# A change to a kernel

A Trainium2 kernel in raw Bass. Each change is traced through the code before it is run; then its result is given, and at the end why.

## The inputs

From the reference program:

~~~python
kernel_name = 'mk_gps_d2_gnn_r32_fb1e00'
~~~

The reference program's inputs, by name, type and shape:

~~~text
x: float32 [625, 512]
src: int32 [10000]
dst: int32 [10000]
L0_gnn_t0: float32 [1]
L0_gnn_mw1_0: float32 [512, 1024]
L0_gnn_mb1_0: float32 [1024]
L0_gnn_mlg_0: float32 [1024]
L0_gnn_mlb_0: float32 [1024]
L0_gnn_mw2_0: float32 [1024, 512]
L0_gnn_mb2_0: float32 [512]
L0_gnn_t1: float32 [1]
L0_gnn_mw1_1: float32 [512, 1024]
L0_gnn_mb1_1: float32 [1024]
L0_gnn_mlg_1: float32 [1024]
L0_gnn_mlb_1: float32 [1024]
L0_gnn_mw2_1: float32 [1024, 512]
L0_gnn_mb2_1: float32 [512]
L0_gnn_t2: float32 [1]
L0_gnn_mw1_2: float32 [512, 1024]
L0_gnn_mb1_2: float32 [1024]
L0_gnn_mlg_2: float32 [1024]
L0_gnn_mlb_2: float32 [1024]
L0_gnn_mw2_2: float32 [1024, 512]
L0_gnn_mb2_2: float32 [512]
L0_gnn_lng_1: float32 [512]
L0_gnn_lnb_1: float32 [512]
L0_gnn_lng_2: float32 [512]
L0_gnn_lnb_2: float32 [512]
L0_gnn_cw: float32 [1536, 512]
L0_gnn_cb: float32 [512]
L0_mix_qkv_w: float32 [512, 1536]
L0_mix_qkv_b: float32 [1536]
L0_mix_ln_g: float32 [512]
L0_mix_ln_b: float32 [512]
L0_mix_out_w: float32 [512, 512]
L0_mix_out_b: float32 [512]
L0_ffn_Wg: float32 [512, 8]
L0_ffn_W1: float32 [8, 512, 64]
L0_ffn_b1: float32 [8, 64]
L0_ffn_W2: float32 [8, 64, 512]
L0_ffn_b2: float32 [8, 512]
L1_gnn_W_e: float32 [8, 512, 64]
L1_gnn_W_r: float32 [8, 512, 64]
L1_gnn_a: float32 [8, 320]
L1_mix_W_qkv: float32 [1536, 512]
L1_mix_b_qkv: float32 [1536]
L1_mix_W_out: float32 [512, 512]
L1_mix_b_out: float32 [512]
L1_ffn_Wg: float32 [512, 8]
L1_ffn_bg: float32 [8]
L1_ffn_W1: float32 [8, 512, 64]
L1_ffn_b1: float32 [8, 64]
L1_ffn_W2: float32 [8, 64, 512]
L1_ffn_b2: float32 [8, 512]
L1_ffn_Ws1: float32 [512, 64]
L1_ffn_bs1: float32 [64]
L1_ffn_Ws2: float32 [64, 512]
L1_ffn_bs2: float32 [512]
~~~

## The kernel

This version passes the check below. Parts that the changes do not touch are left out, as marked.

~~~python
from contextlib import ExitStack
import concourse.bass as bass
from concourse import mybir
F32 = mybir.dt.float32
F16 = mybir.dt.float16
F32R = mybir.dt.float32r
I32 = mybir.dt.int32
U32 = mybir.dt.uint32
ALU = mybir.AluOpType
ACT = mybir.ActivationFunctionType
AX_X = mybir.AxisListType.X
RMAX = bass.bass_isa.ReduceOp.max
N, E, D = 625, 10000, 512
P = 125
NT = N // P
ET = E // P
KC = D // 128
HID = 2 * D
HC = HID // 128
# ... lines 20 to 26 stand in the diff
HALF = 2 * ((N + 3) // 4)
PACK = 4096.0
CHUNKS = [(0, 3), (3, 6), (6, 10)]
LAG = 3
NO_EDGE = -1e30
# ... lines 32 to 34 left out
WIDE = 96
# ... lines 36 to 43 left out
def offsets(parts):
    at, out = 0, {}
    for name, n in parts:
        out[name] = (at, n)
        at += n
# ... lines 49 to 54 stand in the diff
        jobs += [(("qk", i), "dve"), (("v", i), "dve")]
    for l in range(LAYERS):
        for j in range(KC):
            jobs += [(("den", l, j), "dve"), (("num", l, j), "dve")]
        if l == 0:
# ... lines 60 to 66 left out
    jobs += [(("xnT", 1, i), "act") for i in range(NT)]
    jobs += [(("f0", i), "dve") for i in range(NT)]
    jobs += lagged(lambda i: [(("f0T", i), "act")], lambda i: [(("f0o", i), "dve")])
    jobs += [(("xnT", 2, i), "act") for i in range(NT)]
    jobs += [(("hre", i), "dve") for i in range(NT)]
    jobs += [(("hrT", i), "act") for i in range(NT)]
    for j in range(KC):
        jobs += [(("kT", j), "act"), (("qT", j), "act")]
    jobs += [(("v1", i), "dve") for i in range(NT)]
    jobs += [(("kn", j), "act") for j in range(KC)]
    jobs += [(("ctx",), "dve")]
    jobs += [(("oT", j), "act") for j in range(KC)]
    jobs += [(("y1", i), "dve") for i in range(NT)]
# ... lines 80 to 86 left out
    jobs += [(("xnT", 3, i), "act") for i in range(NT)]
# ... lines 88 to 94 left out
            if 0 <= i - n < NT:
                out += step(i - n) or []
    return out
class PsumRing:
    SLOTS = 4
# ... lines 100 to 115 stand in the diff
        last_matmul.then_inc(self.filled_sem, 1)
    def wait_filled(self, eng, name):
        eng.wait_ge(self.filled_sem, self.place[name] + 1)
        return self.slot(name)
    def emptied(self, last_read, name):
        last_read.then_inc(self.emptied_sem[self.nth[self.place[name]][0]], 1)
    def wait_emptied(self, eng, name):
        who, n = self.nth[self.place[name]]
        eng.wait_ge(self.emptied_sem[who], n)
class Steps:
    def __init__(self, eng, sem):
        self.eng, self.sem, self.n = eng, sem, 0
    def did(self, ins):
        ins.then_inc(self.sem, 1)
        self.n += 1
        return self.n
    def wait(self, n=None):
        self.eng.wait_ge(self.sem, self.n if n is None else n)
def build_gps(nc, a, out):
    with ExitStack() as ctx:
        with nc.sbuf_tensor("arena", [128, ARENA], F32) as arena:
            pass
        rounded = {}
        for at, end, name in ((0, 13824, None), (13824, 18944, "ex_low"), (18944, 29184, None),
                              (29184, 34304, "high_0"), (34304, 39424, "high_1"),
                              (39424, ARENA, None)):
            rounded[name] = ctx.enter_context(
                nc.sbuf_tensor(name or f"beneath_{at}", [128, end - at], F32R))
        def sb(name, shape, dt=F32):
            return ctx.enter_context(nc.sbuf_tensor(name, shape, dt))
        signals = {}
        def sig(name):
            if name not in signals:
                signals[name] = ctx.enter_context(nc.semaphore(name))
            return signals[name]
        ps = ctx.enter_context(nc.psum_tensor("ps", [128, 4096], F32))
        ring = PsumRing([ps[:, 1024 * s:1024 * (s + 1)] for s in range(4)], sig("psum_filled"),
                        {"act": sig("scalar_emptied"), "dve": sig("vector_emptied")})
# ... lines 154 to 158 left out
        ident = sb("ident", [128, 128])
        cols = sb("cols", [128, COL_LEN])
        srci = sb("srci", [P, ET], I32)
        dsti = sb("dsti", [P, ET], I32)
# ... lines 163 to 166 left out
        small = sb("small", [128, 64 * 16])
        xn = sb("xn", [P, NT, D])
        xnT = sb("xnT", [128, KC, N])
        def view(at, *shape, parts=128):
            n = 1
            for s in shape:
                n *= s
            v = arena[0:parts, at:at + n]
            if len(shape) == 2:
                v = v.rearrange("p (a b) -> p a b", a=shape[0])
            if len(shape) == 3:
                v = v.rearrange("p (a b c) -> p a b c", a=shape[0], b=shape[1])
            return v
# ... lines 180 to 185 left out
        def col(name, k, lo=0, hi=128):
            at = COL_AT[name][0] + k
            return cols[lo:hi, at:at + 1]
        def row(name, parts=P, lo=0, n=None):
            at, full = ROW_AT[name]
# ... lines 191 to 218 left out
        iota16z = view(35000, 256, parts=P).bitcast(F16)
        srcf = view(35300, ET, parts=P)
        dstf = view(35380, ET, parts=P)
        pairf = view(35460, ET, parts=P)
        dstm = view(36200, ET, parts=P)
        dstw = view(36280, ET, parts=P)
        above = view(36360, ET, parts=P)
# ... lines 226 to 249 left out
        wer = view(5000, KC, 2 * D)
        ar = view(9096, 4, D, parts=P)
        hr = view(11144, NT * TABLE, parts=P).rearrange("p (i c) -> p i c", i=NT)
        hea = view(13784, NT * H * (HD + 1) + WIDE - HD - 1, parts=P)
# ... lines 254 to 264 stand in the diff
        qT = view(0, KC, N)
        v1 = xn[:, :, :]
        wo1 = view(5000, KC, D)
        ctxb = view(2500, KC, 128)
        oT = view(27840, KC, N)
        v1r = view(3100, D, parts=P)
        b1or = view(3700, D, parts=P)
        DT = N * H
        pt = [view(18916 + DT * s, DT, parts=P) for s in range(2)]
# ... lines 274 to 279 stand in the diff
        f1r = view(4996, WX, parts=P)
        g1 = view(13824, NT, WX + 1, parts=P)
        g1T = view(16824, 2, 640)
        mv = sm(0, NT, 2)
        rstd = sm(1, NT)
        nrm2 = small[0:P, 256:336]
        rn = small[0:P, 336:416]
        tn = small[0:P, 416:496]
        pw = small[0:P, 496:536].rearrange("p (i h) -> p i h", i=NT)
        zt = small[0:P, 536:541]
        zmax = small[:, 543:544]
        zall = small[:, 541:542]
        zneg = small[:, 542:543]
        minus_half = small[0:P, 960:1024]
        lg8 = small[0:P, 544:584].rearrange("p (i h) -> p i h", i=NT)
        top8 = small[0:P, 584:624].rearrange("p (i h) -> p i h", i=NT)
        idx8 = small[0:P, 624:664].bitcast(U32).rearrange("p (i h) -> p i h", i=NT)
        idf8 = small[0:P, 664:704].rearrange("p (i h) -> p i h", i=NT)
        p12 = small[0:P, 704:724].rearrange("p (k i) -> p k i", k=4)
        io8 = small[0:P, 724:732]
# ... lines 300 to 307 stand in the diff
        block = ctx.enter_context(nc.Block())
        @block.sync
        def _(sp):
            def load(dst, src, name):
# ... lines 312 to 314 left out
            load(srci[:, :], a["src"].rearrange("(p t) -> p t", t=ET), "edges_loaded")
            load(dsti[:, :], a["dst"].rearrange("(p t) -> p t", t=ET), "edges_loaded")
# ... lines 317 to 323 left out
            for i in range(NT):
                load(pairs_by_src[i].rearrange("p (h d) -> p h d", h=H),
                     fill.unsqueeze(1).to_broadcast([P, H, N]), "pairs_filled")
# ... lines 327 to 363 left out
            for i in range(NT):
                sp.wait_ge(sig("table_ready"), i + 1)
                load(table[P * i:P * (i + 1), :], hr[:, i, :], "table_stored")
            load(wo1, w("w_outT"), "wo1_loaded")
            sp.wait_ge(sig("scattered"), 16 * ET)
            ring.wait_emptied(sp, ("y1", NT - 1))
# ... lines 370 to 383 left out
        def _(pool):
            st = Steps(pool, sig("pool_step"))
            st.did(pool.iota(iotai, pattern=[[1, N]], base=0, channel_multiplier=0,
                             allow_small_or_imprecise_dtypes=True))
            st.did(pool.memset(ident[:, :], 0.0))
            st.wait()
            pool.affine_select(out=ident[:, :], in_=ident[:, :], compare_op=ALU.not_equal, fill=1.0,
                               base=0, pattern=[[-1, 128]],
                               channel_multiplier=1).then_inc(sig("ident_ready"), 1)
            pool.memset(fill, NO_EDGE).then_inc(sig("fill_ready"), 1)
            pool.memset(twos[:, :], 2.0).then_inc(sig("ones_ready"), 1)
            pool.iota(io8, pattern=[[1, H]], base=0, channel_multiplier=0,
                      allow_small_or_imprecise_dtypes=True).then_inc(sig("ones_ready"), 1)
# ... lines 397 to 409 left out
            def leave_exm_low(l):
                for i in range(NT):
                    pool.wait_ge(sig("exm_high"), NT * l + i + 1)
                    pool.tensor_tensor(exm_low[:, i, :], exm[:, i, :],
                                       high[l][:, 1, i, :].bitcast(F32), ALU.subtract)\
# ... lines 415 to 417 left out
            for i in range(NT):
# ... lines 419 to 421 left out
                pool.tensor_scalar(ex[:, i, :], exm[:, i, :], tcol[0:P, 0:1], None, ALU.mult)\
                    .then_inc(sig("messages_ready"), 1)
            largest_exponent(0)
            for i in range(NT):
                pool.wait_ge(sig("ex_ready"), i + 1)
                pool.tensor_tensor(exm[:, i, :], exm[:, i, :], ex[:, i, :], ALU.mult)\
                    .then_inc(sig("exm_ready"), 1)
                pool.wait_ge(sig("exm_ready"), i + 1)
                pool.tensor_tensor(ex_low[:, i, :], ex[:, i, :], high[0][:, 0, i, :].bitcast(F32),
                                   ALU.subtract).then_inc(sig("ex_low_ready"), 1)
# ... lines 432 to 436 left out
            for i in range(NT):
# ... lines 438 to 440 left out
                st.did(pool.tensor_tensor(k3[:, i, :], k3[:, i, :], qk[:, i, D:], ALU.mult))
                st.wait()
                pool.tensor_tensor(k3[:, i, :], k3[:, i, :], qk[:, i, D:], ALU.mult)\
                    .then_inc(sig("k_cubed"), 1)
            rsqrt_ln(NT)
            for l in range(LAYERS):
                lagged(lambda i: rsqrt_ln(), lambda i: None, lambda i: rsqrt_ln() if l else None)
                if l + 1 < LAYERS:
# ... lines 449 to 454 stand in the diff
                pool.indirect_dma_start(
                    out=gs[:, k, :], out_offset=None, in_=table,
                    in_offset=bass.IndirectOffsetOnAxis(ap=ix[:, 3 * k:3 * k + 1], axis=0)
                ).then_inc(sig(f"gathered_{k}"), 16)
                pool.indirect_dma_start(
                    out=gd[:, k, :], out_offset=None, in_=table,
                    in_offset=bass.IndirectOffsetOnAxis(ap=ix[:, 3 * k + 1:3 * k + 2], axis=0)
                ).then_inc(sig(f"gathered_{k}"), 16)
            def scatter(k):
                pool.indirect_dma_start(
                    out=pairs, out_offset=bass.IndirectOffsetOnAxis(
                        ap=ix[:, 3 * k + 2:3 * k + 3], axis=0),
                    in_=sc[:, k, :], in_offset=None).then_inc(sig("scattered"), 16)
            for k in range(GATHERS):
# ... lines 469 to 494 stand in the diff
        @block.tensor
        def _(pe):
            mm = pe.matmul
            def turn(name, src_of, widths, at_of=None):
                slot = ring.claim(pe, name)
                for k, n in enumerate(widths):
                    at = at_of(k)
                    src = src_of(k)
                    rows = src.shape[0]
                    last = pe.transpose(slot[0:n, at:at + rows], src, ident[0:rows, 0:rows])
                ring.filled(last)
            def product(slot, m, lhsT_of, rhs_of, ks, n, extra=None):
                for lo in range(0, n, 512):
                    hi = min(lo + 512, n)
                    for k in range(ks):
                        last = mm(slot[0:m, lo:hi], lhsT_of(k), rhs_of(k)[:, lo:hi],
                                  start=(k == 0), stop=(k == ks - 1))
                return last
# ... lines 513 to 515 left out
            for n, (lo, hi) in enumerate(CHUNKS):
                if n:
                    pe.wait_ge(sig("raw_copied"), n)
                for i in range(NT):
                    mm(ps[0:P, 512 * i:512 * i + HALF], iota16z[:, 0:P], iota16z[:, 0:HALF],
                       start=True, stop=False, skip_group_check=True)
                with pe.Fori(lo, hi) as it:
                    for k in range(ONE_HOTS):
                        pe.wait_ge(sig("one_hots_ready"), it * (2 * ONE_HOTS) + 2 * (k + 1))
                        for i in range(NT):
                            last = mm(ps[0:P, 512 * i:512 * i + HALF],
# ... lines 527 to 529 left out
                        last.then_inc(sig("one_hots_used"), 1)
# ... lines 531 to 539 left out
            for i in range(NT):
                ring.wait_emptied(pe, ("xnT", 0, i))
# ... lines 542 to 547 left out
            def mix0():
# ... lines 549 to 551 left out
                for h in range(H):
                    at = head_at(h)
                    for i in range(NT):
                        v0 = (HD + 1) * (H * i + h)
                        last = mm(slot[:, at:at + WIDE], kf[:, i, 128 * h:128 * (h + 1)],
# ... lines 557 to 563 left out
                def attend(i):
# ... lines 565 to 567 left out
                    for h in range(H):
                        at = head_at(h)
                        last = mm(slot[0:P, at:at + WIDE], qfT[:, i % 2, P * h:P * (h + 1)],
# ... lines 571 to 583 left out
            for l in range(LAYERS):
# ... lines 585 to 588 left out
                for j in range(KC):
                    for n, (name, low) in enumerate((("den", ex_low), ("num", exm_low))):
                        slot = ring.claim(pe, (name, l, j))
                        for b in range(2):
                            for part in (high[l][:, n], low):
                                for i in range(NT):
                                    last = mm(slot[:, 512 * b:512 * b + HALF],
# ... lines 596 to 627 left out
                for i in range(NT):
                    slot = ring.claim(pe, ("cw", l, i))
                    ring.wait_emptied(pe, ("yT", l, i))
                    ring.filled(product(slot, P, nodes(xlT, i), lambda k: cw[:, k, :], KC, D))
            turn_xn(1)
            pe.wait_ge(sig("f0_loaded"), 64)
            for i in range(NT):
                slot = ring.claim(pe, ("f0", i))
                ring.wait_emptied(pe, ("xnT", 1, i))
                ring.filled(product(slot, P, nodes(xnT, i), lambda k: f0w1[:, k, :], KC, WP))
# ... lines 638 to 641 left out
            def out_f0(i):
                slot = ring.claim(pe, ("f0o", i))
                ring.wait_emptied(pe, ("f0T", i))
                for k in range(KC):
                    mm(slot[0:P, 0:D], fT[:, i % 2, P * k:P * (k + 1)], f0w2[:, k, :],
                       start=(k == 0), stop=False)
                ring.filled(mm(slot[0:P, 0:D], twos[:, :], f0b2, start=False, stop=True))
# ... lines 649 to 651 left out
            for i in range(NT):
                slot = ring.claim(pe, ("hre", i))
                ring.wait_emptied(pe, ("xnT", 2, i))
                ring.filled(product(slot, P, nodes(xnT, i), lambda k: wer[:, k, :], KC, 2 * D))
            for i in range(NT):
# ... lines 657 to 675 stand in the diff
            for j in range(KC):
                for i in range(NT):
                    last = mm(slot[:, 128 * j:128 * (j + 1)], kn[:, i, 128 * j:128 * (j + 1)],
# ... lines 679 to 694 stand in the diff
                if i < NT:
                    slot = ring.claim(pe, ("pair", i, h))
                    ring.filled(product(slot, P, lambda k: hrTs[:, h, P * i:P * (i + 1)],
                                        lambda k: hrT[:, h // 2, :], 1, N))
                if g < LAG:
# ... lines 700 to 702 left out
                turn(("exT", i, h), lambda k: S[:, h, P * k:P * (k + 1)], [P] * NT,
                     lambda k: 128 * k)
                if h == H - 1:
                    slot = ring.claim(pe, ("att", i))
                    for h in range(H):
                        ring.wait_emptied(pe, ("exT", i, h))
                        at = head_at(h)
                        for k in range(NT):
                            v0 = (HD + 1) * (H * k + h)
                            last = mm(slot[0:P, at:at + WIDE], exTh[:, h, P * k:P * (k + 1)],
                                      hea[:, v0:v0 + WIDE], start=(k == 0), stop=(k == NT - 1),
                                      skip_group_check=True)
                    ring.filled(last)
            turn_xn(3)
            pe.wait_ge(sig("f1_loaded"), 64)
            for i in range(NT):
                slot = ring.claim(pe, ("f1", i))
                ring.wait_emptied(pe, ("xnT", 3, i))
                ring.filled(product(slot, P, nodes(xnT, i), lambda k: f1w[:, k, :], KC, WP))
# ... lines 722 to 726 left out
            def out_f1(i):
                slot = ring.claim(pe, ("f1o", i))
# ... lines 729 to 736 left out
        def _(act):
# ... lines 738 to 747 left out
            def exponentials(l):
                act.wait_ge(sig("zneg_ready"), l + 1)
                for i in range(NT):
                    act.activation(high[l][:, 0, i, :], ex[:, i, :], ACT.Exp,
                                   bias=zneg[0:P, :]).then_inc(sig("ex_high"), 1)
# ... lines 753 to 759 left out
            def copy_counts(n):
# ... lines 761 to 763 left out
                act.activation(raw, ps[0:P, 0:512 * NT].rearrange("p (i n) -> p i n", i=NT)
                               [:, :, 0:HALF], ACT.Copy).then_inc(sig("raw_copied"), 1)
# ... lines 766 to 770 left out
            for i in range(NT):
                ring.wait_emptied(act, ("qk", i))
                act.activation(th[:, i, :], qk[:, i, :], ACT.Square).then_inc(sig("squares"), 1)
                act.activation(k3[:, i, :], qk[:, i, D:], ACT.Abs).then_inc(sig("k_abs"), 1)
# ... lines 775 to 777 left out
            def halves_tanh(s):
                for i in range(NT):
# ... lines 780 to 783 left out
                    act.activation(t, t, ACT.Tanh, scale=20.0).then_inc(sig("tanh_done"), 1)
# ... lines 785 to 808 left out
            for i in range(NT):
                act.wait_ge(sig("q_powers"), i + 1)
                act.activation(q2[:, i, :], q2[:, i, :], ACT.Exp).then_inc(sig("q_feats"), 1)
# ... lines 812 to 820 left out
            def mo_turned(i):
# ... lines 822 to 824 left out
                for k in range(KC):
                    last = act.activation(moT[:, i % 2, P * k:P * (k + 1)],
                                          slot[:, P * k:P * (k + 1)], ACT.Identity,
                                          scale=col("ln_g", k), bias=col("ln_b", k))
                ring.emptied(last, ("moT", i))
            act.wait_ge(sig("cols_loaded"), 32)
            lagged(q_turned, lambda i: None, mo_turned)
            for l in range(LAYERS):
                for i in range(NT):
                    slot = ring.wait_filled(act, ("gT", l, i))
                    for k in range(HC):
                        at = four_to_bank(k)
                        last = act.activation(gT[:, k, P * i:P * (i + 1)], slot[:, at:at + P],
                                              ACT.Relu, scale=col(f"mlg_{l}", k),
                                              bias=col(f"mlb_{l}", k))
                    ring.emptied(last, ("gT", l, i))
# ... lines 841 to 846 left out
            act.activation(p12[:, 0, :], p12[:, 1, :], ACT.Exp).then_inc(sig("f0_exp"), 1)
# ... lines 848 to 854 left out
                slot = ring.wait_filled(act, ("f0T", i))
                ring.emptied(copy(fT[:, i % 2, :], slot[:, 0:KC * P]), ("f0T", i))
            xn_turned(2)
            for i in range(NT):
# ... lines 859 to 868 stand in the diff
                    ring.emptied(act.activation(ek[:, j, :], slot[:, 0:N], ACT.Identity,
                                                bias=col("k_b", j)), ("kT", j))
                    slot = ring.wait_filled(act, ("qT", j))
                    ring.emptied(act.activation(qT[:, j, :], slot[:, 0:N], ACT.Identity,
                                                bias=col("q_b", j)), ("qT", j))
            def k_exponentials():
                for j in range(KC):
                    act.wait_ge(sig("kmax_ready"), j + 1)
                    act.activation(ek[:, j, :], ek[:, j, :], ACT.Exp, bias=kmax[:, j:j + 1],
                                   accum_out=ksum[:, j:j + 1]).then_inc(sig("ek_ready"), 1)
            def k_natural():
                ring.wait_emptied(act, ("v1", NT - 1))
                for j in range(KC):
                    slot = ring.wait_filled(act, ("kn", j))
                    ring.emptied(copy(kn[:, :, 128 * j:128 * (j + 1)],
                                      slot[0:P, 0:NT * 128].rearrange("p (i c) -> p i c", i=NT)),
                                 ("kn", j))
            def out_turned():
                for j in range(KC):
                    slot = ring.wait_filled(act, ("oT", j))
                    ring.emptied(copy(oT[:, j, :], slot[:, 0:N]), ("oT", j))
            edge_turns(0, 2)
            kq_turned(0, 1)
            edge_turns(2, 4)
            kq_turned(2, 3)
            edge_turns(4, 6)
            k_exponentials()
            edge_turns(6, 8)
# ... lines 897 to 909 stand in the diff
                    if i:
                        ring.wait_filled(act, ("att", i - 1))
                    ring.emptied(copy(exTh[:, h, :].rearrange("p (k n) -> p k n", k=NT),
                                      slot[0:P, 0:NT * 128].rearrange("p (k n) -> p k n", k=NT)
# ... lines 914 to 916 left out
            act.activation(p12[:, 0, :], p12[:, 1, :], ACT.Exp).then_inc(sig("f1_exp"), 1)
# ... lines 918 to 925 left out
        def _(v):
            st = Steps(v, sig("vector_step"))
            TT, TS, STT = v.tensor_tensor, v.tensor_scalar, v.scalar_tensor_tensor
            lns, lns_done = [0], [0]
            def ln_stats(parts):
# ... lines 931 to 937 left out
                TS(mv[:, i, 1:2], mv[:, i, 1:2], LN_EPS, None, ALU.add)\
# ... lines 939 to 977 left out
            def one_hot_turns(lo, hi):
                with v.Fori(lo, hi) as it:
                    for k in range(ONE_HOTS):
                        v.wait_ge(sig("one_hots_used"), it * ONE_HOTS + (k + 1 - ONE_HOTS))
# ... lines 982 to 988 left out
            def largest_exponent(l):
# ... lines 990 to 992 left out
                TS(zneg, zall, -1.0, HEADROOM, ALU.mult, ALU.add).then_inc(sig("zneg_ready"), 1)
            def weigh(l, i):
                v.wait_ge(sig("ex_ready"), NT * l + i + 1)
                TT(exm[:, i, :], exm[:, i, :], ex[:, i, :], ALU.mult).then_inc(sig("exm_ready"), 1)
                v.wait_ge(sig("exm_ready"), NT * l + i + 1)
                TT(ex_low[:, i, :], ex[:, i, :], high[l][:, 0, i, :].bitcast(F32),
                   ALU.subtract).then_inc(sig("ex_low_ready"), 1)
            lower, higher = counts[:, :, 0:HALF], counts[:, :, HALF:]
            def unpack(n):
# ... lines 1002 to 1015 left out
                last = TT(lower, lower.bitcast(F32), raw, ALU.add)
                last.then_inc(sig("unpacked" if n + 1 < len(CHUNKS) else "counts_ready"), 1)
# ... lines 1018 to 1055 left out
            TT(tn, nrm2, rn, ALU.mult).then_inc(sig("norms_ready"), 1)
            for s, name in ((1, "scaled_k"), (0, "scaled_q")):
                for i in range(NT):
                    TT(th[:, i, D * s:D * (s + 1)].rearrange("p (g e) -> p g e", e=HD),
                       qk[:, i, D * s:D * (s + 1)].rearrange("p (g e) -> p g e", e=HD),
                       rn[:, 16 * i + H * s:16 * i + H * (s + 1)].unsqueeze(2)
                       .to_broadcast([P, H, HD]), ALU.mult).then_inc(sig(name), 1)
            def aggregate(l, j):
# ... lines 1064 to 1077 left out
                TT(xT[:, j, :], xT[:, j, :], r[:, 0:N], ALU.add).then_inc(sig("hT_ready"), 1)
# ... lines 1079 to 1097 left out
            for i in range(NT):
                v.wait_ge(sig("q_logs"), i + 1)
                TT(q2[:, i, :].rearrange("p (h e) -> p h e", h=H),
                   q2[:, i, :].rearrange("p (h e) -> p h e", h=H),
                   pw[:, i, :].unsqueeze(2).to_broadcast([P, H, HD]),
                   ALU.mult).then_inc(sig("q_powers"), 1)
# ... lines 1104 to 1207 left out
            for i in range(NT):
                st.did(STT(out=fg1[:, i, :], in0=fh[:, i, :], scalar=p12[:, 2, i:i + 1],
                           in1=f0b1r, op0=ALU.mult, op1=ALU.add))
                STT(out=fg2[:, i, :], in0=fh[:, i, :], scalar=p12[:, 0, i:i + 1],
                    in1=f0b1r, op0=ALU.mult, op1=ALU.add).then_inc(sig("f0_in"), 1)
            for i in range(NT):
                v.wait_ge(sig("f0_gelu"), 2 * (i + 1))
                TT(fg1[:, i, :], fg1[:, i, :], fg2[:, i, :], ALU.add).then_inc(sig("fg_ready"), 1)
# ... lines 1216 to 1225 left out
            for i in range(NT):
# ... lines 1227 to 1229 left out
                ring.emptied(v.tensor_copy(hr[:, i, 0:D], slot[0:P, D:2 * D]), ("hre", i))
# ... lines 1231 to 1233 left out
                for n, t in ((2, he_i), (1, he_i),
                             (3, hr[:, i, 0:D].rearrange("p (h e) -> p h e", h=H))):
                    st.did(TT(tmp[:, n - 1, :].rearrange("p (h e) -> p h e", h=H), t,
                              ar[:, n, :].rearrange("p (h e) -> p h e", h=H), ALU.mult))
                st.wait()
                st.did(v.tensor_reduce(hr[:, i, D:D + H],
                                       tmp[:, 1, :].rearrange("p (h e) -> p h e", h=H),
                                       AX_X, ALU.add))
                st.did(TT(tmp[:, 0, :], tmp[:, 0, :], tmp[:, 2, :], ALU.subtract))
                st.wait()
                v.tensor_reduce(hr[:, i, D + H:D + 2 * H],
# ... lines 1245 to 1250 stand in the diff
                half = slice(HD * (h % 2), HD * (h % 2 + 1))
                ins = TS(hrTs[half, h, :], hrT[half, h // 2, :],
                         col("a_prd", h // 2, HD * (h % 2), HD * (h % 2 + 1)),
                         col("a_difT", h // 2, HD * (h % 2), HD * (h % 2 + 1)), ALU.mult, ALU.add)
            ins.then_inc(sig("hrTs_ready"), 1)
            def k_largest(*js):
                for j in js:
                    ring.wait_emptied(v, ("kT", j))
                    v.tensor_reduce(kmax[:, j:j + 1], ek[:, j, :], AX_X, ALU.max, negate=True)\
                        .then_inc(sig("kmax_ready"), 1)
            def values():
                for i in range(NT):
                    slot = ring.wait_filled(v, ("v1", i))
                    ring.emptied(TT(v1[:, i, :], slot[0:P, 0:D], v1r, ALU.add), ("v1", i))
            def context():
# ... lines 1266 to 1269 left out
                slot = ring.wait_filled(v, ("ctx",))
                for j in range(KC):
                    for g in range(2):
                        r = slice(HD * g, HD * (g + 1))
                        last = TS(ctxb[r, j, HD * g:HD * (g + 1)],
                                  slot[r, 128 * j + HD * g:128 * j + HD * (g + 1)],
                                  krec[r, j:j + 1], None, ALU.mult)
                ring.emptied(last, ("ctx",))
            def mix1_out():
                for i in range(NT):
                    slot = ring.wait_filled(v, ("y1", i))
                    st.did(TT(x[:, i, :], x[:, i, :], b1or, ALU.add))
                    st.wait()
                    ring.emptied(TT(x[:, i, :], x[:, i, :], slot[0:P, 0:D], ALU.add), ("y1", i))
            def index(k, t):
                v.tensor_copy(ix[:, 3 * k:3 * k + 1], srci[:, t]).then_inc(sig("gat_step"), 1)
                v.tensor_copy(ix[:, 3 * k + 1:3 * k + 2], dsti[:, t])\
# ... lines 1287 to 1297 stand in the diff
                v.wait_ge(sig("weighted"), number)
                if sent is not None:
                    v.wait_ge(sig("scattered"), sent)
                v.tensor_reduce(sc[:, k, :], dif[:, k, :].rearrange("p (h e) -> p h e", h=H),
                                AX_X, ALU.add).then_inc(sig("gat_sums"), 1)
# ... lines 1303 to 1335 stand in the diff
            edge_turns(4, 6)
            values()
            edge_turns(6, 10)
# ... lines 1339 to 1350 stand in the diff
                    if h == 0:
                        v.wait_ge(sig(f"pairs_loaded_{i % 2}"), 16 * (i // 2 + 1))
                    p3 = pt[i % 2].rearrange("p (d h) -> p d h", h=H)
                    if i:
                        ring.wait_filled(v, ("exT", i - 1, h))
                    slot = ring.wait_filled(v, ("pair", i, h))
                    ring.emptied(v.tensor_tensor_reduce(
# ... lines 1358 to 1370 stand in the diff
                    ring.emptied(divide_heads(otmp, slot, 1e-16), ("att", j))
                    ring.wait_emptied(v, ("att", j))
                    st.did(TT(x[:, j, :], x[:, j, :], otmp, ALU.add))
            st.wait()
            ln_x()
            v.wait_ge(sig("f1_loaded"), 64)
            for i in range(NT):
                slot = ring.wait_filled(v, ("f1", i))
                ring.emptied(TT(g1[:, i, 0:WX], slot[0:P, 0:WX], f1r, ALU.add), ("f1", i))
# ... lines 1380 to 1388 left out
            for i in range(NT):
                comb = g1[:, i, WX - H:WX]
                st.did(TS(comb, io8, idf8[:, i, 1:2], p12[:, 0, i:i + 1], ALU.is_equal, ALU.mult))
                st.did(TS(lg8[:, i, :], io8, idf8[:, i, 0:1], p12[:, 2, i:i + 1],
                          ALU.is_equal, ALU.mult))
                st.wait()
                st.did(TT(comb, comb, lg8[:, i, :], ALU.add))
                st.did(TS(g1[:, i, D:D + HD], g1[:, i, D:D + HD], 0.0, 0.5, ALU.max, ALU.mult))
# ... lines 1397 to 1399 left out
                STT(out=h3, in0=h3, scalar=0.0, in1=comb.unsqueeze(2).to_broadcast([P, H, HD]),
                    op0=ALU.max, op1=ALU.mult).then_inc(sig("g1_ready"), 1)
# ... lines 1402 to 1451 left out
~~~

## The check

Each version is built for the chip and then run in the instruction-level simulator with its race detector on. The run must end, and the outputs must be finite and agree with the reference within bounds. A version can fail by a data race, a semaphore race, a deadlock, NaN or inf, wrong values, a read of memory that it has not written, or a refusal by the build. The simulator fills memory that was never written with NaN and refuses most reads of bytes that still belong to an earlier tile. The race detector takes semaphore waits and drains, with what follows from them, as order. Queue order serves between TensorE's matmuls and transposes, except in the row-tile case below; on another engine it does not order a compute instruction's write after an earlier compute instruction's read, whatever the distance. It also counts as data races, when nothing orders them, two engines on one PSUM bank and 32-partition quadrant, reads included; two matmuls from different row tiles of one tiling mode into one bank and quadrant; and two Pool instructions in which different Q7 cores both read or both write the same 16 partitions, the cores being counted from each operand's start partition. A wait on an engine's compute instruction covers its earlier compute instructions. Most reads of SBUF or PSUM bytes last written under another tensor's name are refused, padding included.

## Change 1, to the kernel above

~~~diff
--- before.py
+++ after.py
@@ -20,7 +20,9 @@
 H, HD = 8, 64
 LAYERS = 3
 ONE_HOTS = 8
-GATHERS = 4
+TURN = 4
+GATHERS = TURN - 1
+TURNS = ET // TURN
 TABLE = D + 2 * H
 HEADROOM = 64.0
 ARENA = 40500
@@ -49,6 +51,7 @@
     return out, at
 ROW_AT, ROW_LEN = offsets(ROWS)
 COL_AT, COL_LEN = offsets(COLS)
+BESIDE_EDGES = ("kT", "qT", "v1", "kn", "ctx", "oT", "y1")
 def psum_jobs():
     jobs = [(("xnT", 0, i), "act") for i in range(NT)]
     for i in range(NT):
@@ -100,16 +103,21 @@
     def __init__(self, psum, filled, emptied):
         self.psum, self.filled_sem, self.emptied_sem = psum, filled, emptied
         self.place, self.nth, count = {}, [], {"act": 0, "dve": 0}
+        self.at, self.before, last = [], [], {}
         for k, (name, who) in enumerate(psum_jobs()):
             count[who] += 1
             self.place[name] = k
             self.nth.append((who, count[who]))
+            at = k % (2 if name[0] in BESIDE_EDGES else self.SLOTS)
+            self.at.append(at)
+            self.before.append(last.get(at))
+            last[at] = k
     def slot(self, name):
-        return self.psum[self.place[name] % self.SLOTS]
+        return self.psum[self.at[self.place[name]]]
     def claim(self, pe, name):
-        k = self.place[name]
-        if k >= self.SLOTS:
-            who, n = self.nth[k - self.SLOTS]
+        before = self.before[self.place[name]]
+        if before is not None:
+            who, n = self.nth[before]
             pe.wait_ge(self.emptied_sem[who], n)
         return self.slot(name)
     def filled(self, last_matmul):
@@ -254,11 +262,20 @@
         hrT = view(16416, KC, N)
         hrTs = view(35500, H, N)
         gs = view(18916, GATHERS, TABLE, parts=P)
-        gd = view(21028, GATHERS, TABLE, parts=P)
-        dif = view(23140, GATHERS, D, parts=P)
+        gd = view(20500, GATHERS, TABLE, parts=P)
+        edge_hots = view(22084, N + 1, parts=P).bitcast(F16)[:, 0:2 * N]\
+            .rearrange("p (s n) -> p s n", s=2)
+        edge_iota = view(22712, 320, parts=P).bitcast(F16)[:, 0:N]
+        edge_ident = view(33900, 128, parts=P).bitcast(F16)[:, 0:2 * P]\
+            .rearrange("p (s n) -> p s n", s=2)
+        edge_srcf = view(34030, ET, parts=P)
+        edge_dstf = view(34110, ET, parts=P)
+        hotsT = view(34200, NT, P, parts=P)
+        edge_iota32 = view(34840, N, parts=P)
+        dif = view(23140, TURN, D, parts=P)
         tmp = view(23140, 3, D, parts=P)
-        sc = view(25188, GATHERS, H, parts=P)
-        ix = arena[0:P, 25220:25220 + 3 * GATHERS].bitcast(I32)
+        sc = view(25188, TURN, H, parts=P)
+        ix = arena[0:P, 25220:25220 + 3 * TURN].bitcast(I32)
         wqkv1 = view(25240, KC, 3 * D)
         ek = view(31384, KC, N)
         kn = view(25240, NT, D, parts=P)
@@ -274,6 +291,7 @@
         S = view(28916, H, N, parts=P)
         exTh = view(5700, H, N, parts=P)
         otmp = view(11200, D, parts=P)
+        S_low = view(11800, 2, N, parts=P)
         f1w = view(0, KC, WP)
         f1w2 = view(2432, KC, D)
         f1w3 = view(4480, D, parts=HD + H + 1)
@@ -300,8 +318,9 @@
         kmax = small[:, 732:736]
         ksum = small[:, 736:740]
         krec = small[:, 740:744]
-        smax = small[0:P, 744:824].rearrange("p (k h) -> p k h", h=H)
-        rden = small[0:P, 824:840]
+        smax = small[0:P, 744:744 + 88].rearrange("p (k h) -> p k h", h=H)
+        rden = small[0:P, 952:960]
+        ends = small[0:P, 872:952].rearrange("p (i h s) -> p i h s", i=NT, h=H)
         e8 = small[0:P, 840:872].rearrange("p (k h) -> p k h", h=H)
         def four_to_bank(k):
             return 512 * (k // 4) + P * (k % 4)
@@ -449,6 +468,8 @@
                     largest_exponent(l + 1)
                     leave_exm_low(l + 1)
             rsqrt_ln(2 * NT)
+            pool.iota(edge_iota32, pattern=[[1, N]], base=0, channel_multiplier=0,
+                      allow_small_or_imprecise_dtypes=True).then_inc(sig("edge_iota_ready"), 1)
             pool.wait_ge(sig("table_stored"), 16 * NT)
             pool.wait_ge(sig("pairs_filled"), 16 * NT)
             def gather(k):
@@ -469,26 +490,27 @@
                 pool.wait_ge(sig("indices_ready"), k + 1)
                 gather(k)
             def gather_and_scatter(it, k):
-                pool.wait_ge(sig("indices_ready"), it * GATHERS + k + 1)
-                pool.sem_inc(sig("gathers_begun"), 1)
-                gather(k)
-                pool.wait_ge(sig("scores_ready"), it * GATHERS + (k - GATHERS + 1))
+                if k < GATHERS:
+                    pool.wait_ge(sig("indices_ready"), it * GATHERS + k + 1)
+                    pool.sem_inc(sig("gathers_begun"), 1)
+                    gather(k)
+                pool.wait_ge(sig("scores_ready"), it * TURN + (k - TURN + 1))
                 if not (isinstance(it, int) and it == 1 and k == 0):
-                    pool.wait_ge(sig("scattered"), it * (16 * GATHERS) + 16 * (k - GATHERS))
+                    pool.wait_ge(sig("scattered"), it * (16 * TURN) + 16 * (k - TURN))
                 pool.sem_inc(sig("scatters_begun"), 1)
                 scatter(k)
-            for k in range(GATHERS):
+            for k in range(TURN):
                 gather_and_scatter(1, k)
-            with pool.Fori(2, ET // GATHERS) as it:
-                for k in range(GATHERS):
+            with pool.Fori(2, TURNS) as it:
+                for k in range(TURN):
                     gather_and_scatter(it, k)
-            for k in range(GATHERS):
-                pool.wait_ge(sig("scores_ready"), ET - GATHERS + k + 1)
-                pool.wait_ge(sig("scattered"), 16 * (ET - GATHERS + k))
+            for k in range(TURN):
+                pool.wait_ge(sig("scores_ready"), ET - TURN + k + 1)
+                pool.wait_ge(sig("scattered"), 16 * (ET - TURN + k))
                 scatter(k)
             for i in range(NT):
                 for h in range(H):
-                    pool.wait_ge(sig("pair_exp"), i * H + h + 1)
+                    pool.wait_ge(sig("larger_ready"), i * H + h + 1)
                     pool.tensor_tensor(S[:, h, :], S[:, h, :], counts[:, i, 0:N].bitcast(F32),
                                        ALU.mult).then_inc(sig("pair_weighted"), 1)
             rsqrt_ln(NT)
@@ -657,19 +679,48 @@
                 ring.wait_emptied(pe, ("hre", i))
                 turn(("hrT", i), lambda k: hr[:, i, 128 * k:128 * (k + 1)], [128] * KC,
                      four_to_bank)
+            turned, product_at = ring.psum[2], ring.psum[3]
+            def edge_turn(it):
+                pe.wait_ge(sig("edge_hots_ready"), it + 1)
+                for i in range(NT):
+                    for s in range(2):
+                        at = 512 * (i // 4) + P * (i % 4)
+                        last = mm(turned[0:P, at:at + P], edge_hots[:, s, P * i:P * (i + 1)],
+                                  edge_ident[:, s, :], start=(s == 0), stop=(s == 1))
+                last.then_inc(sig("edge_turned"), 1)
+                if not isinstance(it, int):
+                    pe.wait_ge(sig("scores_ready"), it * TURN)
+                pe.wait_ge(sig("hotsT_ready"), it + 1)
+                for b, n in ((0, 256), (1, 256 + H)):
+                    for i in range(NT):
+                        last = mm(product_at[0:P, 512 * b:512 * b + n], hotsT[:, i, :],
+                                  hr[:, i, 256 * b:256 * b + n], start=(i == 0),
+                                  stop=(i == NT - 1))
+                last.then_inc(sig("edge_product"), 1)
+            def edge_turns(lo, hi):
+                with pe.Fori(lo, hi) as it:
+                    edge_turn(it)
+            ring.wait_emptied(pe, ("hrT", NT - 1))
+            pe.wait_ge(sig("table_ready"), NT)
+            edge_turn(0)
+            edge_turns(1, 2)
             pe.wait_ge(sig("mix1_loaded"), 48)
-            for j in range(KC):
-                for name, lo in (("kT", D), ("qT", 0)):
-                    slot = ring.claim(pe, (name, j))
-                    ring.filled(product(
-                        slot, 128, lambda k: wqkv1[:, k, lo + 128 * j:lo + 128 * (j + 1)],
-                        lambda k: xnT[:, k, :], KC, N))
+            for js, turns in (((0, 1), (2, 4)), ((2, 3), (4, 6))):
+                for j in js:
+                    for name, lo in (("kT", D), ("qT", 0)):
+                        slot = ring.claim(pe, (name, j))
+                        ring.filled(product(
+                            slot, 128, lambda k: wqkv1[:, k, lo + 128 * j:lo + 128 * (j + 1)],
+                            lambda k: xnT[:, k, :], KC, N))
+                edge_turns(*turns)
             for i in range(NT):
                 slot = ring.claim(pe, ("v1", i))
                 ring.filled(product(slot, P, nodes(xnT, i), lambda k: wqkv1[:, k, 2 * D:], KC, D))
+            edge_turns(6, 8)
             for j in range(KC):
                 pe.wait_ge(sig("ek_ready"), j + 1)
                 turn(("kn", j), lambda k: ek[:, j, P * k:P * (k + 1)], [P] * NT, lambda k: 128 * k)
+            edge_turns(8, 10)
             slot = ring.claim(pe, ("ctx",))
             ring.wait_emptied(pe, ("kn", KC - 1))
             ring.wait_emptied(pe, ("v1", NT - 1))
@@ -679,16 +730,20 @@
                               v1[:, i, 128 * j:128 * (j + 1)], start=(i == 0),
                               stop=(i == NT - 1), skip_group_check=True)
             ring.filled(last)
+            edge_turns(10, 12)
             ring.wait_emptied(pe, ("ctx",))
             for j in range(KC):
                 slot = ring.claim(pe, ("oT", j))
                 ring.filled(product(slot, 128, lambda k: ctxb[:, j, :],
                                     lambda k: qT[:, j, :], 1, N))
+            edge_turns(12, 14)
             ring.wait_emptied(pe, ("oT", KC - 1))
             pe.wait_ge(sig("wo1_loaded"), 16)
             for i in range(NT):
                 slot = ring.claim(pe, ("y1", i))
                 ring.filled(product(slot, P, nodes(oT, i), lambda k: wo1[:, k, :], KC, D))
+            edge_turns(14, TURNS)
+            pe.wait_ge(sig("scores_ready"), ET)
             pe.wait_ge(sig("hrTs_ready"), 1)
             for g in range(NT * H + LAG):
                 i, h = divmod(g, H)
@@ -859,10 +914,20 @@
                 empty_turned(("hrT", i), hrT[:, :, P * i:P * (i + 1)], P)
             def edge_turns(lo, hi):
                 with act.Fori(lo, hi) as it:
+                    act.wait_ge(sig("edge_turned"), it + 1)
+                    act.activation(hotsT[:, 0:4, :], ring.psum[2][0:P, 0:4 * P]
+                                   .rearrange("p (i n) -> p i n", i=4), ACT.Copy)\
+                       .then_inc(sig("scalar_edge_step"), 1)
+                    act.activation(hotsT[:, 4, :], ring.psum[2][0:P, 512:512 + P], ACT.Copy)\
+                       .then_inc(sig("hotsT_ready"), 1)
                     for k in range(GATHERS):
                         act.wait_ge(sig("differences"), it * GATHERS + k + 1)
                         act.activation(dif[:, k, :], dif[:, k, :], ACT.Abs)\
                            .then_inc(sig("abs_ready"), 1)
+                    act.wait_ge(sig("edge_product"), it + 1)
+                    act.activation(dif[:, GATHERS, :].rearrange("p (b n) -> p b n", b=2),
+                                   ring.psum[3][0:P, :].rearrange("p (b n) -> p b n", b=2)
+                                   [:, :, 0:256], ACT.Abs).then_inc(sig("abs_ready"), 1)
             def kq_turned(*js):
                 for j in js:
                     slot = ring.wait_filled(act, ("kT", j))
@@ -897,13 +962,18 @@
             k_natural()
             edge_turns(8, 12)
             out_turned()
-            edge_turns(12, ET // GATHERS)
+            edge_turns(12, TURNS)
             for g in range(NT * H + LAG):
                 i, h = divmod(g, H)
                 if i < NT:
-                    act.wait_ge(sig("leaky_ready"), g + 1)
+                    act.wait_ge(sig("bias_ready"), g + 1)
+                    if g >= 2:
+                        act.wait_ge(sig("larger_ready"), g - 1)
+                    act.activation(S_low[:, g % 2, :], S[:, h, :], ACT.Exp, scale=0.2,
+                                   bias=smax[:, 3 + h, 1:2]).then_inc(sig("exp_low"), 1)
+                    act.wait_ge(sig("exp_low"), g + 1)
                     act.activation(S[:, h, :], S[:, h, :], ACT.Exp,
-                                   bias=smax[:, 1, h:h + 1]).then_inc(sig("pair_exp"), 1)
+                                   bias=smax[:, 3 + h, 0:1]).then_inc(sig("pair_exp"), 1)
                 if g >= LAG:
                     i, h = divmod(g - LAG, H)
                     slot = ring.wait_filled(act, ("exT", i, h))
@@ -1245,6 +1315,9 @@
                                 tmp[:, 0, :].rearrange("p (h e) -> p h e", h=H),
                                 AX_X, ALU.add).then_inc(sig("table_ready"), 1)
                 v.wait_ge(sig("table_ready"), i + 1)
+                st.did(TT(ends[:, i, :, 0], hr[:, i, D:D + H], hr[:, i, D + H:], ALU.add))
+                st.wait()
+                st.did(TS(ends[:, i, :, 1], ends[:, i, :, 0], 0.2, None, ALU.mult))
             ring.wait_emptied(v, ("hrT", NT - 1))
             st.wait()
             for h in range(H):
@@ -1287,11 +1360,20 @@
                     .then_inc(sig("indices_ready"), 1)
             def difference(k, landed):
                 v.wait_ge(sig(f"gathered_{k}"), landed)
-                TT(dif[:, k, :], gs[:, k, 0:D], gd[:, k, 0:D], ALU.subtract)\
+                TT(dif[:, k, :], gd[:, k, 0:D], gs[:, k, 0:D], ALU.subtract)\
                     .then_inc(sig("differences"), 1)
-                TT(e8[:, k, :], gs[:, k, D + H:D + 2 * H], gd[:, k, D:D + H], ALU.add)\
+                TT(e8[:, k, :], gd[:, k, D:D + H], gs[:, k, D:D + H], ALU.subtract)\
                     .then_inc(sig("gat_ends"), 1)
-            def score(k, t, number, sent):
+            def edge_one_hots(it):
+                if not (isinstance(it, int) and it == 0):
+                    v.wait_ge(sig("edge_turned"), it)
+                t = slice(GATHERS, TURN) if isinstance(it, int) and it == 0 \
+                    else bass.ds(it * TURN + GATHERS, 1)
+                TS(edge_hots[:, 0, :], edge_iota, edge_dstf[:, t], None, ALU.is_equal)\
+                    .then_inc(sig("gat_step"), 1)
+                TS(edge_hots[:, 1, :], edge_iota, edge_srcf[:, t], None, ALU.is_equal)\
+                    .then_inc(sig("edge_hots_ready"), 1)
+            def score(k, t, number, ends_number, sent):
                 v.wait_ge(sig("abs_ready"), number)
                 TT(dif[:, k, :], dif[:, k, :], ar[:, 0, :], ALU.mult)\
                     .then_inc(sig("weighted"), 1)
@@ -1303,33 +1385,50 @@
                 v.tensor_copy(ix[:, 3 * k + 2:3 * k + 3], pairi[:, t])\
                     .then_inc(sig("gat_pairs"), 1)
                 v.wait_ge(sig("gat_sums"), number)
-                v.wait_ge(sig("gat_ends"), number)
-                TT(sc[:, k, :], sc[:, k, :], e8[:, k, :], ALU.add)\
-                    .then_inc(sig("scores_ready"), 1)
+                if k < GATHERS:
+                    v.wait_ge(sig("gat_ends"), ends_number)
+                    e = e8[:, k, :]
+                else:
+                    e = ring.psum[3][0:P, 768:768 + H]
+                TT(sc[:, k, :], sc[:, k, :], e, ALU.add).then_inc(sig("scores_ready"), 1)
+            def edge_tile(it, k):
+                static = isinstance(it, int)
+                def one(at):
+                    return slice(at, at + 1) if static else bass.ds(at, 1)
+                def ready():
+                    if k < GATHERS:
+                        difference(k, (it + 1) * 32)
+                        if not (static and it + 1 == TURNS):
+                            index(k, one((it + 1) * TURN + k))
+                    elif not (static and it + 1 == TURNS):
+                        edge_one_hots(it + 1)
+                if k:
+                    ready()
+                if not (static and it == 0 and k == 0):
+                    sent = (it - 1) * (16 * TURN) + 16 * k
+                    slot = (k - 1) % TURN
+                    done = it * GATHERS + k if k else None
+                    score(slot, one(it * TURN + (k - 1)), it * TURN + k, done,
+                          None if static and sent <= 0 else sent)
+                if not k:
+                    ready()
+            def edge_turns(lo, hi):
+                with v.Fori(lo, hi) as it:
+                    for k in range(TURN):
+                        edge_tile(it, k)
             for k in range(GATHERS):
                 index(k, slice(k, k + 1))
-            for k in range(GATHERS):
-                difference(k, 32)
-                index(k, slice(GATHERS + k, GATHERS + k + 1))
-                if k:
-                    score(k - 1, slice(k - 1, k), k, None)
-            def edge_tile(it, k):
-                def ready():
-                    difference(k, (it + 1) * 32)
-                    index(k, bass.ds((it + 1) * GATHERS + k, 1))
-                if k:
-                    ready()
-                sent = (it - 1) * (16 * GATHERS) + 16 * k
-                score((k - 1) % GATHERS, bass.ds(it * GATHERS + (k - 1), 1), it * GATHERS + k,
-                      None if isinstance(it, int) and sent == 0 else sent)
-                if not k:
-                    ready()
-            for k in range(GATHERS):
-                edge_tile(1, k)
-            def edge_turns(lo, hi):
-                with v.Fori(lo, hi) as it:
-                    for k in range(GATHERS):
-                        edge_tile(it, k)
+            st.did(v.tensor_copy(edge_srcf, srci[:, :]))
+            st.did(v.tensor_copy(edge_dstf, dsti[:, :]))
+            v.wait_ge(sig("edge_iota_ready"), 1)
+            st.did(v.tensor_copy(edge_iota, edge_iota32))
+            st.did(v.tensor_copy(edge_ident[:, 0, :], ident[0:P, 0:P]))
+            st.did(TS(edge_ident[:, 1, :], ident[0:P, 0:P], -1.0, None, ALU.mult))
+            st.wait()
+            edge_one_hots(0)
+            for it in range(2):
+                for k in range(TURN):
+                    edge_tile(it, k)
             k_largest(0, 1)
             edge_turns(2, 4)
             k_largest(2, 3)
@@ -1339,12 +1438,10 @@
             context()
             edge_turns(10, 14)
             mix1_out()
-            edge_turns(14, ET // GATHERS - 1)
-            LAST = ET - GATHERS
-            score(GATHERS - 1, slice(LAST - 1, LAST), LAST, 16 * (LAST - GATHERS))
-            for k in range(GATHERS):
-                difference(k, 32 * (ET // GATHERS))
-                score(k, slice(LAST + k, LAST + k + 1), LAST + k + 1, 16 * (LAST + k + 1 - GATHERS))
+            edge_turns(14, TURNS - 1)
+            for k in range(TURN):
+                edge_tile(TURNS - 1, k)
+            score(GATHERS, slice(ET - 1, ET), ET, None, 16 * (ET - TURN))
             for g in range(NT * H + LAG):
                 i, h = divmod(g, H)
                 if i < NT:
@@ -1358,13 +1455,19 @@
                         S[:, h, :], slot[0:P, 0:N], p3[:, :, h], 1.0, -3e38, ALU.add, ALU.max,
                         smax[:, 0, h:h + 1]), ("pair", i, h))
                     ring.wait_emptied(v, ("pair", i, h))
-                    st.did(TS(smax[:, 2, h:h + 1], smax[:, 0, h:h + 1], -0.2, None, ALU.mult))
+                    st.did(STT(out=smax[:, 2, h:h + 1], in0=smax[:, 0, h:h + 1], scalar=-1.0,
+                               in1=ends[:, i, h, 0:1], op0=ALU.mult, op1=ALU.subtract))
                     st.wait()
-                    st.did(STT(out=smax[:, 1, h:h + 1], in0=smax[:, 0, h:h + 1], scalar=-1.0,
+                    st.did(STT(out=smax[:, 1, h:h + 1], in0=smax[:, 2, h:h + 1], scalar=0.2,
                                in1=smax[:, 2, h:h + 1], op0=ALU.mult, op1=ALU.min))
                     st.wait()
-                    STT(out=S[:, h, :], in0=S[:, h, :], scalar=0.2, in1=S[:, h, :],
-                        op0=ALU.mult, op1=ALU.max).then_inc(sig("leaky_ready"), 1)
+                    TS(smax[:, 3 + h, 0:2], ends[:, i, h, :], smax[:, 1, h:h + 1], None, ALU.add)\
+                        .then_inc(sig("bias_ready"), 1)
+                if 1 <= g <= NT * H:
+                    v.wait_ge(sig("pair_exp"), g)
+                    before = S[:, (g - 1) % H, :]
+                    TT(before, before, S_low[:, (g - 1) % 2, :], ALU.max)\
+                        .then_inc(sig("larger_ready"), 1)
                 if g >= LAG and (g - LAG) % H == H - 1:
                     j = (g - LAG) // H
                     slot = ring.wait_filled(v, ("att", j))
~~~

### Trace

1. Hunks in order.
- Constants: `TURN = 4`, `GATHERS = 3`, `TURNS = 20`.
- `BESIDE_EDGES` and `PsumRing`: named jobs use ring slots `k % 2`; `claim` waits on the slot's last user.
- Views: `gd` moves; `edge_hots`, `edge_iota`, `edge_ident`, `edge_srcf`, `edge_dstf`, `hotsT`, `edge_iota32`, `S_low` are new; `dif`, `sc`, `ix` keep four slots.
- `small`: `smax` grows, `rden` moves, `ends` is new.
- Pool: an iota, three gathers and four scatters a turn, and `larger_ready` before the weighting.
- PE: `edge_turn` in `psum[2]` and `psum[3]`, interleaved with mix 1.
- Act: `hotsT` copies, a fourth Abs, two exponentials per pair tile.
- Vector: `ends`, swapped difference, `edge_one_hots`, new `score` and `edge_tile`, new bias and max.

2. Do the new views overlap? `gs` 18916–20500, `gd` –22084, `edge_hots` –22710, `edge_iota` 22712–23032, `dif` 23140–25188, `sc` –25220, `ix` –25232, `wqkv1` 25240–31384, `ek` –33884. Then `edge_ident` 33900–34028, `edge_srcf` 34030–34110, `edge_dstf` –34190, `hotsT` 34200–34825, `edge_iota32` 34840–35465, `hrTs` 35500–40500. All are disjoint. F16 counts fit: 1250 of 1252, 625 of 640, 250 of 256. A later overlap is `S`, 28916–33916, over the first 16 words of `edge_ident`. `S` is written after the last `score`, which waited `abs_ready` 80; act waited `edge_product` 20 before that Abs, and it follows PE's last identity read. `pt[0]` covers `edge_hots`, but sp waits `scattered` 16*ET, which lies behind the same chain.

3. `S_low` 11800–13050 lies on `hr` (11144–13784). Act writes it only after passing `edge_product` 20, the last PE read of `hr`; `otmp` ends at 11712. `small`: `smax` 744–832, `e8` 840–872, `ends` 872–952, `rden` 952–960, `minus_half` at 960. `rden` shrinks from 16 to 8 words; `divide_heads` is left out, though eight heads need eight. Some earlier owners of 33900–35465 are left out too. Pool's iota follows `rsqrt_ln(2 * NT)`, which by its count should come after the f0 outputs.

4. Ring: could slots 2 and 3 still be in use at turn 0? PE waits `("hrT", NT - 1)`; five hrT jobs cover all four slots and each claim waited for the previous user. On return to four slots, `pair` claims see the old hrT users, but `pe.wait_ge(sig("scores_ready"), ET)` stands before them, covering act's and vector's reads of both slots.

5. Edge turn on PE. Transposes: i=0..3 at 0,125,250,375 in bank 4, i=4 in bank 5. Each i starts with s=0 and accumulates s=1 at once, so the bits cleared by a later start hurt nothing. The result is dst hot minus src hot, [node, edge]. The product gives columns 0:256 in bank 6 and 0:264 in bank 7; columns 256–263 of the second are `hr[D:D+H]`, read at 768. F16 pairs with F16, fp32 with fp32, and widths are below 512.

6. Is `turned` overwritten early? PE turn `it` comes after `hotsT_ready` `it`, incremented by act's second copy, which covers the first. `hotsT` rewritten early? Act passed `edge_product` of the preceding turn. `psum[3]`: PE waits `scores_ready` `it * TURN`, e.g. 4 at it=1, which is exactly tile 3's score. Act and vector share bank 7: vector reads only after `abs_ready`, so act's read is complete. `dif[:, 3]` rewritten by act follows the same scores wait. `edge_hots` for turn it+1 waits `edge_turned` it+1.

7. Counts. Turn 0: difference 0; difference 1, score 1; difference 2, score 2; hots for turn 1, score 3. Turn 1, k=0: score number 4, slot 3, no ends wait, `sent` 0 so None. k=1: number 5, `gat_ends` 4, `sent` 16, tile 0 scattered. Middle it=10, k=2: number 42, ends 32, sent 608 = 16*38, and tile 41 reuses tile 37's slot. Last: it=19, k=3 number 79, ends 60; then number 80, sent 1216 = 16*76. Gathers: `indices_ready` at it=1,k=0 is 4, the first index after three; final 60. `gathered_k` reaches 32*20, with both DMAs of the pair required, and the next pair starts only behind the index written after the difference.

8. Pool: at it=1,k=3 there is no gather; scatter slot 3 waits `scores_ready` 4 and `scattered` 48. One scatter is in flight at a time, so partial DMA counts, which the Trainium skill's DMA page warns of, do not mix. The tail waits 77..80 and 1216..1264. Vector's turn-1 score 4 needs nothing scattered; score 5 needs tile 0, which Pool scatters after gather (1,0), whose index was made in turn 0. No circle.

9. Interleaving deadlock? PE: 0–1, kT/qT 0,1, 2–3, kT/qT 2,3, 4–5, v1, 6–7, kn, 8–9, ctx, 10–11, oT, 12–13, y1, 14–19. Act: 0–1, kq 0,1, 2–3, kq 2,3, 4–5, exponentials, 6–7, kn, 8–11, oT, 12–19. Vector: 0–1, kmax 0,1, 2–3, kmax 2,3, 4–5, v1, 6–9, ctx, 10–13, y1, 14–19. PE's turn 2 needs `scores_ready` 8 from vector after kmax 0,1; that needs kT 1, already issued by PE. Turn 6 needs vector past v1, issued earlier on PE. Turn 10 needs vector past context, and ctx is issued before it. Turn 8 needs score 32, available after act's turn 7. Turn 14 needs vector past y1, issued just before. Two ring slots suffice, since the emptying engine reaches each group without a later PE turn.

10. Algebra. Old end term: src `[D+H:]` plus dst `[D:D+H]`; new: dst minus src of `[D:D+H]`, short by `ends[src]`, constant over a row of `pairs_by_src`. `smax2` = -(max+ends), `smax1` = min(0.2*that, that), minus leaky of the true max. The biases are ends and 0.2*ends plus `smax1`; the larger of the two exponentials is exp of the leaky score. Both arguments stay at or below about 0. A row with no edge would round near 2e29 and could give inf times a zero count under fused scale and bias; with 10000 edges over 625 nodes, if drawn uniformly, such a row is very improbable.

11. Pair loop. g=0: `bias_ready` 1, `exp_low` 1, in-place Exp, `pair_exp` 1. Vector at g=1 waits `pair_exp` 1 and writes the max; Pool waits `larger_ready` 1. Act at g=2 waits `larger_ready` 1, so `S_low[0]` is free. The in-place Exp waits `exp_low` g+1, closing the write after read. g=40 takes tile 39. At g=10, act's exT 7 needs Pool's tile 7, whose max vector made at g=8; att 0 follows. `smax[:, 3+h]` is rewritten eight tiles later, behind `pair_exp`.

12. First reads. Vector reads `ident` and `edge_iota32` after `edge_iota_ready`, which covers Pool's earlier work. `edge_srcf`, `edge_dstf`, `edge_iota` and `edge_ident` are closed by `st.wait()` before `edge_one_hots(0)`. `ends` is closed by the `st.wait()` after the hrT wait. `hr` is covered on PE by `table_ready` NT. No GpSimd instruction touches PSUM.

13. Weighing: no fault follows from printed lines. The riskiest new access is PE overwriting `psum[3]` while act and vector read it; `pe.wait_ge(sig("scores_ready"), it * TURN)` closes it. Residual risk lies in unseen views beneath 33900–35465, `divide_heads`, and an edgeless row. The forecast is a pass.

Verdict before the run: it passes the check (chance of passing: 77 in 100).

### Result

The version failed with a data race.

~~~text
PsumBankConflict: PSUM bank conflict (core 0): DVE READ(ps) and the earlier PE WRITE(ps) both use PSUM bank 7, partitions 0-31, and nothing orders them: the earlier instruction is PE instruction #1840 and engine DVE is only synchronized with PE instructions through #1820.
Prior Instruction I-2609 :  PE Matmult out=[dt.float32@ps_set+3584:[[4096, 125], [1, 264]]] in=[dt.float32@arena_set+13512:[[40500, 125], [1, 264]], dt.float32@arena_set+34700:[[40500, 125], [1, 125]]] start_tensor_calc=False stop_tensor_calc=True tile_size=(128, 128) tile_position=(0, 0)  update:S[edge_product]++1
Current Instruction I-6641 : DVE TensorTensor wait:S[gat_sums]>=4 out=[dt.float32@arena_set+25212:[[40500, 125], [1, 8]]] in=[dt.float32@arena_set+25212:[[40500, 125], [1, 8]], dt.float32@ps_set+3840:[[4096, 125], [1, 8]]] op=AluOpType.add  update:S[scores_ready]++1
~~~

## Trying a fix

The vector engine (DVE) reads `ring.psum[3][0:P, 768:768 + H]` (`ps_set+3840`) for tile 3's score, `gat_sums>=4`; #1840 is a PE product in the same bank 7. An edge turn has 10 + 10 matmuls, so #1820 and #1840 fit the last products of turns 0 and 1, if each `mm` counts once. DVE knows turn 0 through `abs_ready` 4. Turn 1 should wait for `scores_ready` 4, but the new `if not isinstance(it, int):` drops that wait for every integer. Likely `pe.Fori(1, 2)`, having one trip, hands over the integer 1; PE then needs only `hotsT_ready` 2, which act can give without that score. A repair must skip the wait at turn 0 alone, before the product. Pool's and vector's integer tests already name their turn.

~~~diff
--- before.py
+++ after.py
@@ -689,5 +689,5 @@
                                   edge_ident[:, s, :], start=(s == 0), stop=(s == 1))
                 last.then_inc(sig("edge_turned"), 1)
-                if not isinstance(it, int):
+                if not (isinstance(it, int) and it == 0):
                     pe.wait_ge(sig("scores_ready"), it * TURN)
                 pe.wait_ge(sig("hotsT_ready"), it + 1)
~~~

Turn 1 now waits for `scores_ready` 4 whether `it` is an integer or a register, so its product follows the vector read, and act's next rewrite of `dif[:, GATHERS, :]` follows too. Score 4 needs only `abs_ready` 4 and turn 0's product, so no circle arises. The reading of `Fori(1, 2)` rests on instruction counts. The pair loop has not yet run and may hide another fault. Chance of passing: 77 in 100.

The patched version passed the check.

The pass confirms that the restored wait closes the bank 7 conflict and that the pair loop passes. The old and new conditions differ only for an integer other than 0, so the change from a failure to a pass also bears out that `it` is an integer in `pe.Fori(1, 2)`. The patched version was not run on a chip. The patch cures the fault and gives up the overlap of turn 1's product with tile 3's score. The repair need not skip the wait at turn 0, as the try says it must: there it would ask for 0, which is met at once. No other printed place needs mending.

## Why change 1 failed

A chip is exposed to the same fault: by the Trainium skill's PSUM page, a TensorE write and a VectorE read at once on one bank and quadrant collide. Even apart in time, tile 3 could take turn 1's end term (not run). Before the change, edge scores read no PSUM, and each ring slot was reused only after `claim` had waited for its last reader.

The trace in hindsight. Step 6 went wrong. It says PE waits "`scores_ready` `it * TURN`, e.g. 4 at it=1", and leaves out the line above it, `if not isinstance(it, int):`. In effect it took the guard to exempt turn 0 alone, which holds only if `it` is symbolic in `edge_turns(1, 2)`. Its remark that act's rewrite of `dif[:, 3]` "follows the same scores wait" fails for turn 1 for the same reason; that rewrite is still safe, because act first waits `differences` 4, which vector sends after tile 3's add. Step 13 rested the forecast on the same wait, again without its guard.

The printed code offered the doubt: the condition drops the wait for every integer, not for zero alone, while the vector helper writes `isinstance(it, int) and it == 0`. No other wait orders vector's read at column 768 before turn 1's product, since `edge_one_hots(it + 1)` stands before the score of tile 3.

A smaller slip is in step 4: only slots 2 and 3 show old `hrT` users at the `pair` claims. Slots 0 and 1 were last used by jobs of `BESIDE_EDGES`. The `scores_ready` wait it cites, with `ET`, still covers both edge slots.

To carry over. When a loop is split into static turns and `Fori` ranges and a wait is guarded by `isinstance(it, int)`, evaluate the guard for every turn, one-trip ranges included, and ask what orders a PSUM overwrite where the wait drops out.
